# A change to a kernel

A Trainium2 kernel in raw Bass. Each change is traced through the code before it is run; then its result is given, and at the end why.

## The inputs

The reference program's inputs, by name, type and shape:

~~~text
dense_ctx: float32 [512, 16]
ids: int32 [512, 39]
tbl_0: float32 [125000, 16]
tbl_1: float32 [125000, 16]
tbl_2: float32 [1250, 16]
tbl_3: float32 [1250, 16]
tbl_4: float32 [12500, 16]
tbl_5: float32 [1000, 16]
tbl_6: float32 [1250, 16]
tbl_7: float32 [125000, 16]
tbl_8: float32 [1000, 16]
tbl_9: float32 [1000, 16]
tbl_10: float32 [1000, 16]
tbl_11: float32 [1250, 16]
tbl_12: float32 [1250, 16]
tbl_13: float32 [1250, 16]
tbl_14: float32 [1250, 16]
tbl_15: float32 [1250, 16]
tbl_16: float32 [12500, 16]
tbl_17: float32 [1000, 16]
tbl_18: float32 [12500, 16]
tbl_19: float32 [1000, 16]
tbl_20: float32 [1250, 16]
tbl_21: float32 [125000, 16]
tbl_22: float32 [125000, 16]
tbl_23: float32 [125000, 16]
tbl_24: float32 [1250, 16]
tbl_25: float32 [125000, 16]
tbl_26: float32 [125000, 16]
tbl_27: float32 [1000, 16]
tbl_28: float32 [125000, 16]
tbl_29: float32 [12500, 16]
tbl_30: float32 [12500, 16]
tbl_31: float32 [1000, 16]
tbl_32: float32 [1250, 16]
tbl_33: float32 [12500, 16]
tbl_34: float32 [12500, 16]
tbl_35: float32 [125000, 16]
tbl_36: float32 [1250, 16]
tbl_37: float32 [125000, 16]
tbl_38: float32 [1250, 16]
W_top1: float32 [400, 512]
b_top1: float32 [512]
W_top2: float32 [512, 256]
b_top2: float32 [256]
W_top3: float32 [256, 1]
L0_rec_W0: float32 [128, 1521]
L0_rec_b0: float32 [128]
L0_rec_W1: float32 [128, 4992]
L0_rec_b1: float32 [128]
L0_rec_W2: float32 [128, 4992]
L0_rec_b2: float32 [128]
~~~

## The kernel

This version passes the check below.

~~~python
from contextlib import ExitStack
import concourse.bass as bass
from concourse import mybir
F32 = mybir.dt.float32
F32R = mybir.dt.float32r
I32 = mybir.dt.int32
ALU = mybir.AluOpType
ACT = mybir.ActivationFunctionType
AX = mybir.AxisListType
P = 128
BATCH, FIELDS, DIM, HID = 512, 39, 16, 128
CTX = 16
TOP1, TOP2 = 512, 256
TILE_B = P // DIM
TILES = 4
GROUP_B = TILE_B * TILES
GROUP_N = P * TILES
GROUPS = BATCH // GROUP_B
NT = GROUPS * TILES
QUARTERS = P // GROUP_B
PER_Q = -(-FIELDS // QUARTERS)
SHORT_Q = FIELDS - PER_Q * (QUARTERS - 1)
COLS = QUARTERS * PER_Q
REPS, CHUNKS = 3, 7
ROWS = REPS * FIELDS
LAST_ROWS = 2 * FIELDS
HALF = (FIELDS - 1) // 2
BANK_F = 4
BANKS = -(-FIELDS // BANK_F)
LAST_F = FIELDS - BANK_F * (BANKS - 1)
RING = 5
GRAM = FIELDS + 1
ACT_SCALES = (1, 3, 5, 7, 9)
DVE_SCALES = (0, 2, 4, 6, 8)
POOL_SUMS = ((1, 3), (5,), (7,))
DVE_SUMS = ((0, 2), (4,), (6,), (8,))
N_ACT, N_DVE = len(ACT_SCALES), len(DVE_SCALES)
PRODUCTS = TILES * N_ACT
assert N_ACT == N_DVE
N_POOL_SUM, N_CHAIN, N_TAIL = len(POOL_SUMS), len(DVE_SUMS), 4
PAIR_SLOTS = ((1, 2), (1, 3), (1, 4), (2, 0), (2, 1), (2, 3), (2, 4))
LAYER0_SLOTS = ((1, 9), (2, 1), (2, 3), (2, 5), (2, 7), (3, 0), (3, 2))
EARLY = 4
def fields_of(m):
    return BANK_F if m < BANKS - 1 else LAST_F
def tower(nc, dense_ctx, ids, table, bases, W_top1, b_top1, W_top2, b_top2, W_top3,
          W0, b0, W1, b1, W2, b2, out):
    ctx = ExitStack()
    with ctx:
        def sb(name, shape, dt=F32):
            return ctx.enter_context(nc.sbuf_tensor(name, shape, dt))
        def pb(name):
            return ctx.enter_context(nc.psum_tensor(name, [P, 512], F32))
        def sem(name):
            return ctx.enter_context(nc.semaphore(name))
        ident = sb("ident", [P, P])
        mask = sb("mask", [P, TILE_B])
        ids_all = sb("ids_all", [P, GROUPS, PER_Q], I32)
        base = sb("base", [P, PER_Q], I32)
        idx = [sb(f"idx{u}", [P, PER_Q], I32) for u in range(2)]
        emb = [sb(f"emb{u}", [P, PER_Q, DIM]) for u in range(2)]
        embq = [sb(f"embq{u}", [P, DIM, PER_Q]) for u in range(2)]
        embt = [sb(f"embt{u}", [GROUP_B, DIM, COLS]) for u in range(2)]
        x0t = [sb(f"x0t{u}", [P, TILES, COLS]) for u in range(2)]
        x0t3 = sb("x0t3", [P, TILES, ROWS])
        x0r = sb("x0r", [ROWS, GROUP_N])
        late = sb("late", [P, CHUNKS * GROUP_N])
        x1h = [sb(f"x1h{u}", [P, GROUP_N], F32R) for u in range(2)]
        x1l = [sb(f"x1l{u}", [P, GROUP_N], F32R) for u in range(2)]
        w0t = sb("w0t", [ROWS, CHUNKS, HID])
        w1h = sb("w1h", [P, FIELDS * HID], F32R)
        w1l = sb("w1l", [P, FIELDS * HID], F32R)
        w2t = sb("w2t", [P, FIELDS, HID])
        prod = [sb(f"prod{m}", [P, BANK_F * HID]) for m in range(BANKS)]
        acc_d = [sb(f"acc_d{u}", [P, BANK_F * HID]) for u in range(2)]
        acc_p = [sb(f"acc_p{u}", [P, BANK_F * HID]) for u in range(2)]
        x2t = [sb(f"x2t{u}", [P, HID]) for u in range(2)]
        bdiag = [sb(f"bdiag{u}", [P, TILE_B, GRAM]) for u in range(2)]
        gram = sb("gram", [P, GRAM, BATCH])
        z0raw = sb("z0raw", [P, BATCH])
        b0c = sb("b0c", [P, 1])
        b2c = sb("b2c", [P, 1])
        b0s = sb("b0s", [P, 1])
        b2s = sb("b2s", [P, 1])
        wt3 = sb("wt3", [P, TOP2 // P])
        bt1 = sb("bt1", [P, TOP1 // P])
        bt2 = sb("bt2", [P, TOP2 // P])
        dctx = sb("dctx", [P, BATCH // P, CTX])
        yrow = x0r[0:1, :]
        flat = gram[:, :, :].rearrange("p c b -> p (c b)")
        w1raw = flat[:, 0:FIELDS * HID]
        w2raw = flat[:, 5120:5120 + FIELDS * HID]
        w0raw = flat[:, 10240:10240 + FIELDS * FIELDS]
        w0sym = flat[:, 12288:12288 + CHUNKS * ROWS]
        pairs = late[0:ROWS, :].rearrange("p (c n) -> p c n", c=CHUNKS)
        wt1 = late[:, 0:3 * TOP1].rearrange("p (c n) -> p c n", c=3)
        wt2 = late[:, 3 * TOP1:3 * TOP1 + TOP1 // P * TOP2].rearrange("p (c n) -> p c n", n=TOP2)
        wt1c = late[0:CTX, 5 * GROUP_N:6 * GROUP_N]
        dctxt = late[0:CTX, 6 * GROUP_N:7 * GROUP_N]
        z0s, z2s = prod[0], prod[1]
        h1 = [prod[2 + c] for c in range(TOP1 // P)]
        h2 = [prod[6 + c] for c in range(TOP2 // P)]
        x0d = nc.dram_tensor("x0_scratch", [2, 2 * FIELDS, GROUP_N], F32, kind="Internal").ap()
        yb = [pb(f"yb{i}") for i in range(RING)]
        p0 = pb("p0")
        pt = pb("pt")
        pg = pb("pg")
        ids_in = sem("ids_in")
        idx_ready = sem("idx_ready")
        gathered = [sem(f"gathered{u}") for u in range(2)]
        embq_ready = sem("embq_ready")
        embt_in = sem("embt_in")
        weights_in = sem("weights_in")
        w2_in = sem("w2_in")
        small_in = sem("small_in")
        b1_in = sem("b1_in")
        dense_in = sem("dense_in")
        consts = sem("consts")
        w0_sym = sem("w0_sym")
        w_turned = sem("w_turned")
        w_hi = sem("w_hi")
        w_lo = sem("w_lo")
        columns_free = sem("columns_free")
        x0t_in = sem("x0t_in")
        x0t3_ready = sem("x0t3_ready")
        x0_turned = sem("x0_turned")
        x0r_ready = sem("x0r_ready")
        x0d_out = sem("x0d_out")
        rolled_in = [sem(f"rolled_in{h}") for h in range(2)]
        pairs_ready = sem("pairs_ready")
        l0_done = sem("l0_done")
        x1h_ready = sem("x1h_ready")
        x1l_ready = sem("x1l_ready")
        z0_ready = sem("z0_ready")
        bank_ready = sem("bank_ready")
        act_scaled = sem("act_scaled")
        dve_scaled = sem("dve_scaled")
        pool_summed = sem("pool_summed")
        chain_summed = sem("chain_summed")
        tail_summed = sem("tail_summed")
        bdiag_ready = sem("bdiag_ready")
        gram_done = sem("gram_done")
        gram_copied = sem("gram_copied")
        z2_done = sem("z2_done")
        z_ready = sem("z_ready")
        ctx_turned = sem("ctx_turned")
        bias_ready = sem("bias_ready")
        h1_done = sem("h1_done")
        h1_ready = sem("h1_ready")
        h2_done = sem("h2_done")
        h2_ready = sem("h2_ready")
        y_done = sem("y_done")
        y_ready = sem("y_ready")
        y_out = sem("y_out")
        def wait_scaled(eng, T, m):
            if m in ACT_SCALES:
                eng.wait_ge(act_scaled, T * N_ACT + ACT_SCALES.index(m) + 1)
            else:
                eng.wait_ge(dve_scaled, T * N_DVE + DVE_SCALES.index(m) + 1)
        def wait_product_free(eng, T, m):
            for k, ms in enumerate(POOL_SUMS):
                if m in ms:
                    eng.wait_ge(pool_summed, T * N_POOL_SUM + k + 1)
            for k, ms in enumerate(DVE_SUMS):
                if m in ms:
                    eng.wait_ge(chain_summed, T * N_CHAIN + k + 1)
            if m == BANKS - 1:
                eng.wait_ge(tail_summed, T * N_TAIL + 1)
        def at_least(T, n):
            return not isinstance(T, int) or T >= n
        W_BANKS = -(-FIELDS // 4)
        W0_BANKS = -(-CHUNKS // 4)
        TURNS = W0_BANKS + 2 * W_BANKS
        block = ctx.enter_context(nc.Block())
        @block.sync
        def _(sp):
            sp.dma_start(base[:, :], bases).then_inc(ids_in, 16)
            for h in range(QUARTERS):
                n = PER_Q if h < QUARTERS - 1 else SHORT_Q
                sp.dma_start(ids_all[h * GROUP_B:(h + 1) * GROUP_B, :, 0:n],
                             ids[:, h * PER_Q:h * PER_Q + n].rearrange("(g b) i -> b g i", b=GROUP_B)).then_inc(ids_in, 16)
            sp.dma_start(w0raw, W0).then_inc(weights_in, 16)
            sp.dma_start(w1raw, W1).then_inc(weights_in, 16)
            sp.dma_start(w2raw, W2).then_inc(w2_in, 16)
            sp.dma_start(dctx[:, :, :], dense_ctx.rearrange("(c p) n -> p c n", p=P)).then_inc(small_in, 16)
            with nc.allow_non_contiguous_dma(reason="a few bias columns"):
                sp.dma_start(wt3[:, :], W_top3.rearrange("(c p) n -> p (c n)", p=P)).then_inc(small_in, 16)
                sp.dma_start(bt1[:, :], b_top1.rearrange("(c p) -> p c", p=P)).then_inc(small_in, 16)
                sp.dma_start(bt2[:, :], b_top2.rearrange("(c p) -> p c", p=P)).then_inc(small_in, 16)
            def samples(g, u):
                for h in range(QUARTERS):
                    sp.dma_start(embt[u][:, :, h * PER_Q:(h + 1) * PER_Q],
                                 embq[u][h * GROUP_B:(h + 1) * GROUP_B, :, :]).then_inc(embt_in, 16)
            def columns(g, u):
                for t in range(TILES):
                    sp.dma_start(x0t[u][:, t, :], embt[u][t * TILE_B:(t + 1) * TILE_B, :, :]).then_inc(x0t_in, 16)
            def rolled(g, u):
                sp.wait_ge(x0r_ready, g + 1)
                sp.dma_start(x0d[u, :, :], x0r[0:2 * FIELDS, :]).then_inc(x0d_out, 16)
                sp.wait_ge(x0d_out, (g + 1) * 16)
                for h, (c0, c1) in enumerate(((0, EARLY), (EARLY, CHUNKS))):
                    for q in range(REPS):
                        n = c1 - c0 - (1 if q == REPS - 1 and c1 == CHUNKS else 0)
                        first = x0d[u, c0 + CHUNKS * q:c0 + CHUNKS * q + FIELDS, :]
                        row = first.ap[0][0]
                        src = bass.AP(first.tensor, first.offset, [[row, FIELDS], [row, n], [1, GROUP_N]])
                        sp.dma_start(pairs[q * FIELDS:(q + 1) * FIELDS, c0:c0 + n, :], src).then_inc(rolled_in[h], 16)
            def period(g, u, more=2):
                if more > 0:
                    if at_least(g, 1):
                        sp.wait_ge(act_scaled, g * PRODUCTS)
                        sp.wait_ge(dve_scaled, g * PRODUCTS)
                        sp.wait_ge(bdiag_ready, g * PRODUCTS)
                        sp.sem_inc(columns_free, 1)
                    sp.wait_ge(embt_in, (g + 2) * (16 * QUARTERS))
                    columns(g + 1, 1 - u)
                    rolled(g + 1, 1 - u)
                if more > 1:
                    sp.wait_ge(embq_ready, g + 3)
                    samples(g + 2, u)
            sp.wait_ge(embq_ready, 1)
            samples(0, 0)
            sp.wait_ge(embt_in, 16 * QUARTERS)
            columns(0, 0)
            rolled(0, 0)
            sp.wait_ge(embq_ready, 2)
            samples(1, 1)
            period(0, 0)
            period(1, 1)
            with sp.Fori(1, GROUPS // 2 - 1) as it:
                period(it * 2, 0)
                period(it * 2 + 1, 1)
            period(GROUPS - 2, 0, 1)
            sp.wait_ge(l0_done, GROUPS)
            sp.dma_start(wt1, W_top1[0:3 * P, :].rearrange("(c p) n -> p c n", p=P)).then_inc(dense_in, 16)
            sp.dma_start(wt1c, W_top1[3 * P:3 * P + CTX, :]).then_inc(dense_in, 16)
            sp.dma_start(wt2, W_top2.rearrange("(c p) n -> p c n", p=P)).then_inc(dense_in, 16)
            sp.wait_ge(y_ready, 1)
            sp.dma_start(out.rearrange("b n -> n b"), yrow).then_inc(y_out, 16)
            sp.wait_ge(y_out, 16)
        @block.gpsimd
        def _(pool):
            def rows_of(g, u):
                pool.tensor_tensor(idx[u][:, 0:SHORT_Q], ids_all[:, g, 0:SHORT_Q] if isinstance(g, int) else
                                   ids_all[:, bass.ds(g, 1), 0:SHORT_Q].rearrange("p g i -> p (g i)"),
                                   base[:, 0:SHORT_Q], ALU.add).then_inc(idx_ready, 1)
                n = (QUARTERS - 1) * GROUP_B
                pool.tensor_tensor(idx[u][0:n, SHORT_Q:PER_Q], ids_all[0:n, g, SHORT_Q:PER_Q] if isinstance(g, int) else
                                   ids_all[0:n, bass.ds(g, 1), SHORT_Q:PER_Q].rearrange("p g i -> p (g i)"),
                                   base[0:n, SHORT_Q:PER_Q], ALU.add).then_inc(idx_ready, 1)
            def gather(u, i):
                n = P if i < SHORT_Q else (QUARTERS - 1) * GROUP_B
                pool.indirect_dma_start(emb[u][0:n, i, :], None, table[:, :],
                                        bass.IndirectOffsetOnAxis(idx[u][0:n, i:i + 1], 0)).then_inc(gathered[u], 16)
            for u in range(2):
                pool.memset(emb[u][:, :, :], 0.0).then_inc(consts, 1)
            pool.wait_ge(consts, 2)
            pool.wait_ge(ids_in, 16 * (1 + QUARTERS))
            for u in range(2):
                rows_of(u, u)
                pool.wait_ge(idx_ready, 2 * (u + 1))
                for i in range(PER_Q):
                    gather(u, i)
            pool.memset(ident[:, :], 1.0).then_inc(consts, 1)
            pool.memset(mask[:, :], 1.0).then_inc(consts, 1)
            pool.wait_ge(consts, 3)
            pool.affine_select(out=ident[:, :], in_=ident[:, :], compare_op=ALU.is_equal, fill=0.0,
                               base=0, pattern=[[-1, P]], channel_multiplier=1).then_inc(consts, 1)
            pool.wait_ge(consts, 5)
            pool.affine_select(out=mask[:, :], in_=mask[:, :], compare_op=ALU.is_ge, fill=0.0,
                               base=0, pattern=[[-DIM, TILE_B]], channel_multiplier=1).then_inc(consts, 1)
            pool.wait_ge(consts, 6)
            pool.affine_select(out=mask[:, :], in_=mask[:, :], compare_op=ALU.is_ge, fill=0.0,
                               base=DIM - 1, pattern=[[DIM, TILE_B]], channel_multiplier=-1).then_inc(consts, 1)
            pool.wait_ge(consts, 7)
            for u in range(2):
                pool.tensor_copy(bdiag[u][:, :, FIELDS], mask[:, :]).then_inc(consts, 1)
            def tile(g, t, u):
                T = g * TILES + t
                if at_least(T, 2):
                    pool.wait_ge(gram_done, T - 1)
                pool.tensor_tensor(bdiag[t % 2][:, :, 0:FIELDS],
                                   mask[:, :, None].to_broadcast([P, TILE_B, FIELDS]),
                                   x0t[u][:, t, None, 0:FIELDS].to_broadcast([P, TILE_B, FIELDS]),
                                   ALU.mult).then_inc(bdiag_ready, N_ACT)
            def sums(g, t, k):
                T = g * TILES + t
                acc = acc_p[t % 2]
                for m in POOL_SUMS[k]:
                    wait_scaled(pool, T, m)
                if k == 0:
                    if at_least(T, 2):
                        pool.wait_ge(tail_summed, (T - 2) * N_TAIL + 2)
                    a, b = (prod[m][:, :] for m in POOL_SUMS[0])
                    pool.tensor_tensor(acc[:, :], a, b, ALU.add).then_inc(pool_summed, 1)
                else:
                    pool.wait_ge(pool_summed, T * N_POOL_SUM + k)
                    pool.tensor_tensor(acc[:, :], acc[:, :], prod[POOL_SUMS[k][0]][:, :],
                                       ALU.add).then_inc(pool_summed, 1)
            def period(g, u, more):
                pool.wait_ge(x0t_in, (g + 1) * (16 * TILES))
                todo = list(range(PER_Q)) if more else []
                if more:
                    pool.wait_ge(embq_ready, g + 1)
                for t in range(TILES):
                    tile(g, t, u)
                    if more and t == 0:
                        rows_of(g + 2, u)
                    for s in range(N_POOL_SUM):
                        if more and t == 0 and s == 0:
                            pool.wait_ge(idx_ready, 2 * (g + 3))
                        sums(g, t, s)
                        if todo:
                            gather(u, todo.pop(0))
            period(0, 0, True)
            period(1, 1, True)
            with pool.Fori(1, GROUPS // 2 - 1) as it:
                period(it * 2, 0, True)
                period(it * 2 + 1, 1, True)
            period(GROUPS - 2, 0, False)
            period(GROUPS - 1, 1, False)
        @block.scalar
        def _(act):
            with nc.allow_non_contiguous_dma(reason="a few bias columns"):
                act.dma_start(b0c[:, :], b0.rearrange("(p n) -> p n", n=1)).then_inc(small_in, 16)
                act.dma_start(b2c[:, :], b2.rearrange("(p n) -> p n", n=1)).then_inc(small_in, 16)
            act.dma_start(prod[BANKS - 1][:, LAST_F * HID:BANK_F * HID],
                          b1.rearrange("(a h) -> a h", a=1).to_broadcast([P, HID])).then_inc(b1_in, 16)
            for n in range(W0_BANKS + W_BANKS):
                act.wait_ge(w_turned, n + 1)
                if n < W0_BANKS:
                    for i in range(4 * n, min(4 * n + 4, CHUNKS)):
                        rows = ROWS if i < CHUNKS - 1 else LAST_ROWS
                        op = act.activation(w0t[0:rows, i, :], yb[n % RING][0:rows, (i % 4) * HID:(i % 4 + 1) * HID], ACT.Copy)
                    op.then_inc(w_hi, 1)
                else:
                    j = 4 * (n - W0_BANKS)
                    w = min(4, FIELDS - j) * HID
                    act.activation(w1h[:, j * HID:j * HID + w], yb[n % RING][:, 0:w], ACT.Copy).then_inc(w_hi, 1)
            act.wait_ge(small_in, 16 * 6)
            act.activation(b0s[:, :], b0c[:, :], ACT.Copy, scale=float(DIM)).then_inc(bias_ready, 1)
            act.activation(b2s[:, :], b2c[:, :], ACT.Copy, scale=float(DIM)).then_inc(bias_ready, 1)
            def copy_fields(g):
                act.wait_ge(x0_turned, g + 1)
                if at_least(g, 1):
                    act.wait_ge(pairs_ready, g * CHUNKS)
                act.activation(x0r[:, :], pt[0:ROWS, :], ACT.Copy).then_inc(x0r_ready, 1)
            def dims_outside(g, half_g, u):
                act.wait_ge(gathered[u], (half_g + 1) * (16 * PER_Q))
                if at_least(g, 2):
                    act.wait_ge(embt_in, (g - 1) * (16 * QUARTERS))
                act.activation(embq[u][:, :, :], emb[u][:, :, :].rearrange("p i d -> p d i"),
                               ACT.Copy).then_inc(embq_ready, 1)
            def three_times(g, u):
                act.wait_ge(x0t_in, (g + 1) * (16 * TILES))
                if at_least(g, 1):
                    act.wait_ge(x0_turned, g)
                act.activation(x0t3[:, :, :].rearrange("p t (r j) -> p t r j", r=REPS),
                               x0t[u][:, :, None, 0:FIELDS].to_broadcast([P, TILES, REPS, FIELDS]),
                               ACT.Copy).then_inc(x0t3_ready, 1)
            def high_part(g, u):
                act.wait_ge(l0_done, g + 1)
                if at_least(g, 2):
                    act.wait_ge(bank_ready, (g - 1) * (TILES * BANKS))
                act.activation(x1h[u][:, :], p0[:, :], ACT.Identity, bias=b0c[:, :]).then_inc(x1h_ready, 1)
            def copy_gram(T):
                act.wait_ge(gram_done, T + 1)
                act.activation(gram[:, :, bass.ds(T * TILE_B, TILE_B)],
                               pg[:, 0:TILE_B * GRAM].rearrange("p (b c) -> p c b", c=GRAM),
                               ACT.Copy).then_inc(gram_copied, 1)
            def scale(g, t, u, m):
                T = g * TILES + t
                act.wait_ge(bank_ready, T * BANKS + m + 1)
                if at_least(T, 1):
                    wait_product_free(act, T - 1, m)
                for i in range(fields_of(m)):
                    j = BANK_F * m + i
                    op = act.activation(prod[m][:, i * HID:(i + 1) * HID], yb[m % RING][:, i * HID:(i + 1) * HID],
                                        ACT.Copy, scale=x0t[u][:, t, j:j + 1])
                op.then_inc(act_scaled, 1)
            def period(g, half_g, u, more):
                for t in range(TILES):
                    T = g * TILES + t
                    for n, m in enumerate(ACT_SCALES):
                        scale(g, t, u, m)
                        if more > 0 and (t, n) == (0, 2):
                            three_times(g + 1, 1 - u)
                        if more > 0 and (t, n) == (0, 4):
                            copy_fields(g + 1)
                        if more > 0 and (t, n) == (3, 1):
                            high_part(g + 1, 1 - u)
                        if more > 1 and (t, n) == (3, 4):
                            dims_outside(g + 2, half_g + 1, u)
                        if n == 1 and at_least(T, 2):
                            copy_gram(T - 2)
            dims_outside(0, 0, 0)
            dims_outside(1, 0, 1)
            three_times(0, 0)
            copy_fields(0)
            high_part(0, 0)
            period(0, 0, 0, 2)
            period(1, 0, 1, 2)
            with act.Fori(1, GROUPS // 2 - 1) as it:
                period(it * 2, it, 0, 2)
                period(it * 2 + 1, it, 1, 2)
            period(GROUPS - 2, GROUPS // 2 - 1, 0, 1)
            period(GROUPS - 1, GROUPS // 2 - 1, 1, 0)
            copy_gram(NT - 2)
            copy_gram(NT - 1)
            act.wait_ge(ctx_turned, 1)
            act.activation(dctxt, pt[0:CTX, :], ACT.Copy).then_inc(z_ready, 1)
            act.wait_ge(z0_ready, GROUPS)
            act.wait_ge(pool_summed, NT * N_POOL_SUM)
            act.wait_ge(tail_summed, NT * N_TAIL)
            act.activation(z0s[:, :], z0raw[:, :], ACT.Identity, bias=b0s[:, :]).then_inc(z_ready, 1)
            act.wait_ge(z2_done, 1)
            act.activation(z2s[:, :], p0[:, :], ACT.Identity, bias=b2s[:, :]).then_inc(z_ready, 1)
            for c in range(TOP1 // P):
                act.wait_ge(h1_done, c + 1)
                act.activation(h1[c][:, :], yb[c][:, :], ACT.Relu, bias=bt1[:, c:c + 1]).then_inc(h1_ready, 1)
            for c in range(TOP2 // P):
                act.wait_ge(h2_done, c + 1)
                act.activation(h2[c][:, :], (pt, pg)[c][:, :], ACT.Relu, bias=bt2[:, c:c + 1]).then_inc(h2_ready, 1)
            act.wait_ge(y_done, 1)
            act.activation(yrow, p0[0:1, :], ACT.Copy).then_inc(y_ready, 1)
        @block.vector
        def _(dve):
            dve.wait_ge(weights_in, 32)
            step = FIELDS + 1
            def cut(at, n):
                return w0raw[:, at:at + step * (n - 1) + 1:step]
            for s in range(HALF + 1):
                at = (s % CHUNKS) * ROWS + (s // CHUNKS) * FIELDS
                n = FIELDS - s
                if s == 0:
                    dve.tensor_copy(w0sym[:, at:at + FIELDS], cut(0, FIELDS)).then_inc(w0_sym, 1)
                else:
                    dve.tensor_tensor(w0sym[:, at:at + n], cut(s, n), cut(FIELDS * s, n), ALU.add).then_inc(w0_sym, 1)
                    dve.tensor_tensor(w0sym[:, at + n:at + FIELDS], cut(step * n + s - FIELDS, s),
                                      cut(step * n + FIELDS * (s - FIELDS), s), ALU.add).then_inc(w0_sym, 1)
            for n in range(W0_BANKS, TURNS):
                k = n - W0_BANKS
                j = 4 * (k % W_BANKS)
                w = min(4, FIELDS - j) * HID
                dve.wait_ge(w_turned, n + 1)
                if k < W_BANKS:
                    dve.wait_ge(w_hi, n + 1)
                    dve.tensor_tensor(w1l[:, j * HID:j * HID + w], yb[n % RING][:, 0:w],
                                      w1h[:, j * HID:j * HID + w].bitcast(F32), ALU.subtract).then_inc(w_lo, 1)
                else:
                    dve.tensor_copy(w2t[:, j:j + w // HID, :].rearrange("p j h -> p (j h)"),
                                    yb[n % RING][:, 0:w]).then_inc(w_lo, 1)
            def pair_chunk(g, c):
                rows = ROWS if c < CHUNKS - 1 else LAST_ROWS
                if c == 0:
                    dve.wait_ge(x0r_ready, g + 1)
                if c in (0, EARLY):
                    dve.wait_ge(rolled_in[c // EARLY], (g + 1) * (16 * REPS))
                dve.tensor_tensor(pairs[0:rows, c, :], pairs[0:rows, c, :], x0r[0:rows, :],
                                  ALU.mult).then_inc(pairs_ready, 1)
            def low_part(g, u):
                dve.wait_ge(x1h_ready, g + 1)
                dve.scalar_tensor_tensor(out=x1l[u][:, :], in0=p0[:, :], scalar=b0c[:, :],
                                         in1=x1h[u][:, :].bitcast(F32), op0=ALU.add,
                                         op1=ALU.subtract).then_inc(x1l_ready, 1)
            def sum_dims(g):
                dve.wait_ge(l0_done, g + 1)
                dve.tensor_reduce(z0raw[:, bass.ds(g * GROUP_B, GROUP_B)],
                                  p0[:, :].rearrange("p (b d) -> p b d", d=DIM), AX.X,
                                  ALU.add).then_inc(z0_ready, 1)
            def scale(g, t, u, m):
                T = g * TILES + t
                n = fields_of(m)
                dve.wait_ge(bank_ready, T * BANKS + m + 1)
                if at_least(T, 1):
                    wait_product_free(dve, T - 1, m)
                dve.tensor_tensor(prod[m][:, 0:n * HID].rearrange("p (j h) -> p j h", h=HID),
                                  yb[m % RING][:, 0:n * HID].rearrange("p (j h) -> p j h", h=HID),
                                  x0t[u][:, t, BANK_F * m:BANK_F * m + n, None].to_broadcast([P, n, HID]),
                                  ALU.mult).then_inc(dve_scaled, 1)
            def chain_sum(g, t, k):
                T = g * TILES + t
                acc = acc_d[t % 2]
                for m in DVE_SUMS[k]:
                    wait_scaled(dve, T, m)
                if k == 0:
                    if at_least(T, 2):
                        dve.wait_ge(tail_summed, (T - 1) * N_TAIL)
                    a, b = (prod[m][:, :] for m in DVE_SUMS[0])
                    dve.tensor_tensor(acc[:, :], a, b, ALU.add).then_inc(chain_summed, 1)
                else:
                    dve.wait_ge(chain_summed, T * N_CHAIN + k)
                    dve.tensor_tensor(acc[:, :], acc[:, :], prod[DVE_SUMS[k][0]][:, :],
                                      ALU.add).then_inc(chain_summed, 1)
            def tail_sum(T, p, k):
                acc = acc_d[p]
                if k == 0:
                    dve.wait_ge(chain_summed, (T + 1) * N_CHAIN)
                    wait_scaled(dve, T, BANKS - 1)
                    dve.tensor_tensor(acc[:, :], acc[:, :], prod[BANKS - 1][:, :], ALU.add).then_inc(tail_summed, 1)
                    return
                dve.wait_ge(tail_summed, T * N_TAIL + k)
                if k == 1:
                    dve.wait_ge(pool_summed, (T + 1) * N_POOL_SUM)
                    dve.tensor_tensor(acc[:, :], acc[:, :], acc_p[p][:, :], ALU.add).then_inc(tail_summed, 1)
                elif k == 2:
                    dve.tensor_tensor(acc[:, 0:2 * HID], acc[:, 0:2 * HID], acc[:, 2 * HID:4 * HID],
                                      ALU.add).then_inc(tail_summed, 1)
                else:
                    if at_least(T, 2):
                        dve.wait_ge(gram_done, T - 1)
                    dve.tensor_tensor(x2t[p][:, :], acc[:, 0:HID], acc[:, HID:2 * HID],
                                      ALU.add).then_inc(tail_summed, 1)
            def period(g, u, more):
                for t in range(TILES):
                    T = g * TILES + t
                    for n, m in enumerate(DVE_SCALES):
                        scale(g, t, u, m)
                        if n > 0:
                            chain_sum(g, t, n - 1)
                        if n < N_TAIL and at_least(T, 1):
                            tail_sum(T - 1, (t + 1) % 2, n)
                        if more:
                            if (t, n) in PAIR_SLOTS:
                                pair_chunk(g + 1, PAIR_SLOTS.index((t, n)))
                            if (t, n) == (3, 2):
                                low_part(g + 1, 1 - u)
                            if (t, n) == (3, 3):
                                sum_dims(g + 1)
            for c in range(CHUNKS):
                pair_chunk(0, c)
            low_part(0, 0)
            sum_dims(0)
            dve.wait_ge(b1_in, 16)
            period(0, 0, True)
            period(1, 1, True)
            with dve.Fori(1, GROUPS // 2 - 1) as it:
                period(it * 2, 0, True)
                period(it * 2 + 1, 1, True)
            period(GROUPS - 2, 0, True)
            period(GROUPS - 1, 1, False)
            for k in range(N_TAIL):
                tail_sum(NT - 1, (NT - 1) % 2, k)
        @block.tensor
        def _(pe):
            pe.wait_ge(consts, 9)
            pe.wait_ge(w0_sym, 2 * HALF + 1)
            def wait_bank(n):
                if n < W0_BANKS + RING:
                    if n >= RING:
                        pe.wait_ge(w_hi, n - RING + 1)
                else:
                    pe.wait_ge(w_lo, n - RING - W0_BANKS + 1)
            for n in range(TURNS):
                if n >= RING:
                    wait_bank(n)
                if n == W0_BANKS + W_BANKS:
                    pe.wait_ge(w2_in, 16)
                if n < W0_BANKS:
                    for i in range(4 * n, min(4 * n + 4, CHUNKS)):
                        rows = ROWS if i < CHUNKS - 1 else LAST_ROWS
                        op = pe.transpose(yb[n % RING][0:rows, (i % 4) * HID:(i % 4 + 1) * HID],
                                          w0sym[:, i * ROWS:i * ROWS + rows], ident[:, :])
                else:
                    raw = w1raw if n < W0_BANKS + W_BANKS else w2raw
                    j0 = 4 * ((n - W0_BANKS) % W_BANKS)
                    for j in range(j0, min(j0 + 4, FIELDS)):
                        op = pe.transpose(yb[n % RING][:, (j - j0) * HID:(j - j0 + 1) * HID],
                                          raw[:, j * HID:(j + 1) * HID], ident[:, :])
                op.then_inc(w_turned, 1)
            def turn_fields(g, u):
                pe.wait_ge(x0t3_ready, g + 1)
                if at_least(g, 1):
                    pe.wait_ge(x0r_ready, g)
                for t in range(TILES):
                    op = pe.transpose(pt[0:ROWS, t * P:(t + 1) * P], x0t3[:, t, :], ident[:, :])
                op.then_inc(x0_turned, 1)
            def layer0(g, c):
                if c == 0 and at_least(g, 1):
                    pe.wait_ge(x1h_ready, g)
                    pe.wait_ge(x1l_ready, g)
                    pe.wait_ge(z0_ready, g)
                rows = ROWS if c < CHUNKS - 1 else LAST_ROWS
                pe.wait_ge(pairs_ready, g * CHUNKS + c + 1)
                op = pe.matmul(p0[:, :], w0t[0:rows, c, :], pairs[0:rows, c, :],
                               start=(c == 0), stop=(c == CHUNKS - 1))
                if c == CHUNKS - 1:
                    op.then_inc(l0_done, 1)
            def gram_product(T, p):
                pe.wait_ge(tail_summed, (T + 1) * N_TAIL)
                pe.wait_ge(bdiag_ready, (T + 1) * N_ACT)
                if at_least(T, 1):
                    pe.wait_ge(gram_copied, T)
                pe.matmul(pg[:, 0:TILE_B * GRAM], x2t[p][:, :],
                          bdiag[p][:, :, :].rearrange("p b c -> p (b c)"),
                          start=True, stop=True).then_inc(gram_done, 1)
            def layer1_bank(g, t, u, m):
                T = g * TILES + t
                if m >= RING:
                    wait_scaled(pe, T, m - RING)
                elif at_least(T, 1):
                    wait_scaled(pe, T - 1, m + BANKS - RING)
                w = fields_of(m) * HID
                at = BANK_F * m * HID
                cols = slice(t * P, (t + 1) * P)
                hi, lo = x1h[u][:, cols], x1l[u][:, cols]
                pe.matmul(yb[m % RING][:, 0:w], hi, w1h[:, at:at + w], start=True, stop=False)
                pe.matmul(yb[m % RING][:, 0:w], hi, w1l[:, at:at + w], start=False, stop=False)
                pe.matmul(yb[m % RING][:, 0:w], lo, w1h[:, at:at + w], start=False,
                          stop=True).then_inc(bank_ready, 1)
            def period(g, u, more):
                pe.wait_ge(x1h_ready, g + 1)
                pe.wait_ge(x1l_ready, g + 1)
                for t in range(TILES):
                    T = g * TILES + t
                    for m in range(BANKS):
                        layer1_bank(g, t, u, m)
                        if m == 2 and at_least(T, 2):
                            gram_product(T - 2, t % 2)
                        if m == 8 and t == 0 and more:
                            turn_fields(g + 1, 1 - u)
                        if (t, m) in LAYER0_SLOTS and more:
                            layer0(g + 1, LAYER0_SLOTS.index((t, m)))
            turn_fields(0, 0)
            pe.wait_ge(w_hi, W0_BANKS)
            for c in range(CHUNKS):
                layer0(0, c)
            pe.wait_ge(w_hi, W0_BANKS + W_BANKS)
            pe.wait_ge(w_lo, 2 * W_BANKS)
            period(0, 0, True)
            period(1, 1, True)
            with pe.Fori(1, GROUPS // 2 - 1) as it:
                period(it * 2, 0, True)
                period(it * 2 + 1, 1, True)
            period(GROUPS - 2, 0, True)
            period(GROUPS - 1, 1, False)
            pe.wait_ge(small_in, 16 * 6)
            pe.wait_ge(x0r_ready, GROUPS)
            for c in range(BATCH // P):
                op = pe.transpose(pt[0:CTX, c * P:(c + 1) * P], dctx[:, c, :], ident[:, :])
            op.then_inc(ctx_turned, 1)
            gram_product(NT - 2, 0)
            gram_product(NT - 1, 1)
            pe.wait_ge(gram_copied, NT)
            for j in range(FIELDS):
                op = pe.matmul(p0[:, :], w2t[:, j, :], gram[:, j, :], start=(j == 0), stop=(j == FIELDS - 1))
            op.then_inc(z2_done, 1)
            pe.wait_ge(z_ready, 2)
            pe.wait_ge(dense_in, 16 * 3)
            for c in range(TOP1 // P):
                wait_scaled(pe, NT - 1, BANKS - RING + c)
                cols = slice(c * P, (c + 1) * P)
                pe.matmul(yb[c][:, :], wt1[:, 0, cols], z0s[:, :], start=True, stop=False)
                pe.matmul(yb[c][:, :], wt1[:, 1, cols], gram[:, FIELDS, :], start=False, stop=False)
                pe.matmul(yb[c][:, :], wt1c[:, cols], dctxt, start=False, stop=False)
            pe.wait_ge(z_ready, 3)
            for c in range(TOP1 // P):
                pe.matmul(yb[c][:, :], wt1[:, 2, c * P:(c + 1) * P], z2s[:, :], start=False,
                          stop=True).then_inc(h1_done, 1)
            for c in range(TOP1 // P):
                pe.wait_ge(h1_ready, c + 1)
                for o in range(TOP2 // P):
                    op = pe.matmul((pt, pg)[o][:, :], wt2[:, c, o * P:(o + 1) * P], h1[c][:, :],
                                   start=(c == 0), stop=(c == TOP1 // P - 1))
                    if c == TOP1 // P - 1:
                        op.then_inc(h2_done, 1)
            for c in range(TOP2 // P):
                pe.wait_ge(h2_ready, c + 1)
                op = pe.matmul(p0[0:1, :], wt3[:, c:c + 1], h2[c][:, :], start=(c == 0), stop=(c == TOP2 // P - 1))
            op.then_inc(y_done, 1)
_REST = ["W_top1", "b_top1", "W_top2", "b_top2", "W_top3", "L0_rec_W0", "L0_rec_b0",
         "L0_rec_W1", "L0_rec_b1", "L0_rec_W2", "L0_rec_b2"]
def kernel(**inputs):
    import numpy as _np
    import concourse.bacc as _bacc
    from concourse import mybir as _mybir
    from concourse.bass_utils import run_bass_kernel_spmd as _run
    nc = _bacc.Bacc("TRN2", target_bir_lowering=False, num_devices=1,
                     dynamic_dma_scratch_size=8192)
    arrays, aps = {}, {}
    tables = [_np.asarray(inputs[f"tbl_{j}"]) for j in range(FIELDS)]
    begins = [0]
    for t in tables[:-1]:
        begins.append(begins[-1] + t.shape[0])
    begins += [0] * (COLS - FIELDS)
    laid = {"table": _np.concatenate(tables, axis=0),
            "bases": _np.repeat(_np.array(begins, _np.int32).reshape(QUARTERS, PER_Q), GROUP_B, axis=0)}
    for name in ["dense_ctx", "ids", "table", "bases"] + _REST:
        a = _np.ascontiguousarray(laid[name] if name in laid else inputs[name])
        arrays[f"in_{name}_dram"] = a
        aps[name] = nc.dram_tensor(f"in_{name}_dram", a.shape, _mybir.dt.from_np(a.dtype),
                                   kind="ExternalInput").ap()
    out = nc.dram_tensor("out_0_dram", (BATCH, 1), _mybir.dt.float32, kind="ExternalOutput").ap()
    tower(nc, aps["dense_ctx"], aps["ids"], aps["table"], aps["bases"], *[aps[n] for n in _REST], out)
    r = _run(nc, [arrays], core_ids=[0])
    return r.results[0]["out_0_dram"]
~~~

## The check

Each version is built for the chip and then run in the instruction-level simulator with its race detector on. The run must end, and the outputs must be finite and agree with the reference within bounds. A version can fail by a data race, a semaphore race, a deadlock, NaN or inf, wrong values, a read of memory that it has not written, or a refusal by the build. The simulator fills memory that was never written with NaN and refuses most reads of bytes that still belong to an earlier tile.

## Change 1, to the kernel above

~~~diff
--- before.py
+++ after.py
@@ -30,16 +30,21 @@
 LAST_F = FIELDS - BANK_F * (BANKS - 1)
 RING = 5
 GRAM = FIELDS + 1
-ACT_SCALES = (1, 3, 5, 7, 9)
-DVE_SCALES = (0, 2, 4, 6, 8)
-POOL_SUMS = ((1, 3), (5,), (7,))
-DVE_SUMS = ((0, 2), (4,), (6,), (8,))
+ACT_SCALES = (1, 2, 4, 6, 7, 9)
+DVE_SCALES = (0, 3, 5, 8)
+POOL_SUMS = ((1, 2), (4,), (6,))
+DVE_SUMS = ((0, 3), (5,), (7,), (8,))
 N_ACT, N_DVE = len(ACT_SCALES), len(DVE_SCALES)
-PRODUCTS = TILES * N_ACT
-assert N_ACT == N_DVE
 N_POOL_SUM, N_CHAIN, N_TAIL = len(POOL_SUMS), len(DVE_SUMS), 4
-PAIR_SLOTS = ((1, 2), (1, 3), (1, 4), (2, 0), (2, 1), (2, 3), (2, 4))
-LAYER0_SLOTS = ((1, 9), (2, 1), (2, 3), (2, 5), (2, 7), (3, 0), (3, 2))
+CHAIN_AT = {4: 0, 6: 1, 8: 2}
+LAST_CHAIN_AT = 0
+TAIL_AT = {1: 0, 3: 1, 5: 2, 7: 3}
+GRAM_AT = 2
+PAIR_SLOTS = ((0, 6), (0, 8), (1, 2), (1, 6), (2, 0), (2, 4), (2, 8))
+LAYER0_SLOTS = ((1, 1), (1, 4), (1, 7), (2, 1), (2, 5), (2, 8), (3, 3))
+HIGH_SLOT, LOW_SLOT, Z0_SLOT = (3, 4), (3, 5), (3, 8)
+DIMS_SLOT, THREE_SLOT, TURN_SLOT, COPY_SLOT = (2, 1), (3, 1), (3, 5), (3, 7)
+GATHERS_AT_ONCE = 2
 EARLY = 4
 def fields_of(m):
     return BANK_F if m < BANKS - 1 else LAST_F
@@ -62,6 +67,7 @@
         embq = [sb(f"embq{u}", [P, DIM, PER_Q]) for u in range(2)]
         embt = [sb(f"embt{u}", [GROUP_B, DIM, COLS]) for u in range(2)]
         x0t = [sb(f"x0t{u}", [P, TILES, COLS]) for u in range(2)]
+        x0a = sb("x0a", [P, TILES, COLS])
         x0t3 = sb("x0t3", [P, TILES, ROWS])
         x0r = sb("x0r", [ROWS, GROUP_N])
         late = sb("late", [P, CHUNKS * GROUP_N])
@@ -120,7 +126,8 @@
         w_turned = sem("w_turned")
         w_hi = sem("w_hi")
         w_lo = sem("w_lo")
-        columns_free = sem("columns_free")
+        sp_waited = sem("sp_waited")
+        x0a_in = sem("x0a_in")
         x0t_in = sem("x0t_in")
         x0t3_ready = sem("x0t3_ready")
         x0_turned = sem("x0_turned")
@@ -191,9 +198,9 @@
                 for h in range(QUARTERS):
                     sp.dma_start(embt[u][:, :, h * PER_Q:(h + 1) * PER_Q],
                                  embq[u][h * GROUP_B:(h + 1) * GROUP_B, :, :]).then_inc(embt_in, 16)
-            def columns(g, u):
+            def columns(dst, g, u, done):
                 for t in range(TILES):
-                    sp.dma_start(x0t[u][:, t, :], embt[u][t * TILE_B:(t + 1) * TILE_B, :, :]).then_inc(x0t_in, 16)
+                    sp.dma_start(dst[:, t, :], embt[u][t * TILE_B:(t + 1) * TILE_B, :, :]).then_inc(done, 16)
             def rolled(g, u):
                 sp.wait_ge(x0r_ready, g + 1)
                 sp.dma_start(x0d[u, :, :], x0r[0:2 * FIELDS, :]).then_inc(x0d_out, 16)
@@ -205,26 +212,28 @@
                         row = first.ap[0][0]
                         src = bass.AP(first.tensor, first.offset, [[row, FIELDS], [row, n], [1, GROUP_N]])
                         sp.dma_start(pairs[q * FIELDS:(q + 1) * FIELDS, c0:c0 + n, :], src).then_inc(rolled_in[h], 16)
+            def prepare(g, u):
+                sp.wait_ge(embq_ready, g + 1)
+                samples(g, u)
+                if at_least(g, 1):
+                    sp.wait_ge(x0t3_ready, g)
+                    sp.sem_inc(sp_waited, 1)
+                sp.wait_ge(embt_in, (g + 1) * (16 * QUARTERS))
+                columns(x0a, g, u, x0a_in)
+                rolled(g, u)
             def period(g, u, more=2):
                 if more > 0:
                     if at_least(g, 1):
-                        sp.wait_ge(act_scaled, g * PRODUCTS)
-                        sp.wait_ge(dve_scaled, g * PRODUCTS)
-                        sp.wait_ge(bdiag_ready, g * PRODUCTS)
-                        sp.sem_inc(columns_free, 1)
-                    sp.wait_ge(embt_in, (g + 2) * (16 * QUARTERS))
-                    columns(g + 1, 1 - u)
-                    rolled(g + 1, 1 - u)
+                        sp.wait_ge(act_scaled, g * (TILES * N_ACT))
+                        sp.sem_inc(sp_waited, 1)
+                        sp.wait_ge(dve_scaled, g * (TILES * N_DVE))
+                        sp.wait_ge(bdiag_ready, g * (TILES * N_DVE))
+                    columns(x0t[1 - u], g + 1, 1 - u, x0t_in)
                 if more > 1:
-                    sp.wait_ge(embq_ready, g + 3)
-                    samples(g + 2, u)
-            sp.wait_ge(embq_ready, 1)
-            samples(0, 0)
-            sp.wait_ge(embt_in, 16 * QUARTERS)
-            columns(0, 0)
-            rolled(0, 0)
-            sp.wait_ge(embq_ready, 2)
-            samples(1, 1)
+                    prepare(g + 2, u)
+            prepare(0, 0)
+            columns(x0t[0], 0, 0, x0t_in)
+            prepare(1, 1)
             period(0, 0)
             period(1, 1)
             with sp.Fori(1, GROUPS // 2 - 1) as it:
@@ -282,7 +291,7 @@
                 pool.tensor_tensor(bdiag[t % 2][:, :, 0:FIELDS],
                                    mask[:, :, None].to_broadcast([P, TILE_B, FIELDS]),
                                    x0t[u][:, t, None, 0:FIELDS].to_broadcast([P, TILE_B, FIELDS]),
-                                   ALU.mult).then_inc(bdiag_ready, N_ACT)
+                                   ALU.mult).then_inc(bdiag_ready, N_DVE)
             def sums(g, t, k):
                 T = g * TILES + t
                 acc = acc_p[t % 2]
@@ -310,8 +319,9 @@
                         if more and t == 0 and s == 0:
                             pool.wait_ge(idx_ready, 2 * (g + 3))
                         sums(g, t, s)
-                        if todo:
-                            gather(u, todo.pop(0))
+                        for i in todo[:GATHERS_AT_ONCE]:
+                            gather(u, i)
+                        del todo[:GATHERS_AT_ONCE]
             period(0, 0, True)
             period(1, 1, True)
             with pool.Fori(1, GROUPS // 2 - 1) as it:
@@ -351,12 +361,12 @@
                     act.wait_ge(embt_in, (g - 1) * (16 * QUARTERS))
                 act.activation(embq[u][:, :, :], emb[u][:, :, :].rearrange("p i d -> p d i"),
                                ACT.Copy).then_inc(embq_ready, 1)
-            def three_times(g, u):
-                act.wait_ge(x0t_in, (g + 1) * (16 * TILES))
+            def three_times(g):
+                act.wait_ge(x0a_in, (g + 1) * (16 * TILES))
                 if at_least(g, 1):
                     act.wait_ge(x0_turned, g)
                 act.activation(x0t3[:, :, :].rearrange("p t (r j) -> p t r j", r=REPS),
-                               x0t[u][:, :, None, 0:FIELDS].to_broadcast([P, TILES, REPS, FIELDS]),
+                               x0a[:, :, None, 0:FIELDS].to_broadcast([P, TILES, REPS, FIELDS]),
                                ACT.Copy).then_inc(x0t3_ready, 1)
             def high_part(g, u):
                 act.wait_ge(l0_done, g + 1)
@@ -370,6 +380,8 @@
                                ACT.Copy).then_inc(gram_copied, 1)
             def scale(g, t, u, m):
                 T = g * TILES + t
+                if t == 0 and m == ACT_SCALES[0]:
+                    act.wait_ge(x0t_in, (g + 1) * (16 * TILES))
                 act.wait_ge(bank_ready, T * BANKS + m + 1)
                 if at_least(T, 1):
                     wait_product_free(act, T - 1, m)
@@ -381,23 +393,26 @@
             def period(g, half_g, u, more):
                 for t in range(TILES):
                     T = g * TILES + t
-                    for n, m in enumerate(ACT_SCALES):
-                        scale(g, t, u, m)
-                        if more > 0 and (t, n) == (0, 2):
-                            three_times(g + 1, 1 - u)
-                        if more > 0 and (t, n) == (0, 4):
-                            copy_fields(g + 1)
-                        if more > 0 and (t, n) == (3, 1):
+                    for m in range(BANKS):
+                        if m in ACT_SCALES:
+                            scale(g, t, u, m)
+                        if more > 0 and (t, m) == HIGH_SLOT:
                             high_part(g + 1, 1 - u)
-                        if more > 1 and (t, n) == (3, 4):
+                        if more > 1 and (t, m) == DIMS_SLOT:
                             dims_outside(g + 2, half_g + 1, u)
-                        if n == 1 and at_least(T, 2):
+                        if more > 1 and (t, m) == THREE_SLOT:
+                            three_times(g + 2)
+                        if more > 1 and (t, m) == COPY_SLOT:
+                            copy_fields(g + 2)
+                        if m == GRAM_AT and at_least(T, 2):
                             copy_gram(T - 2)
             dims_outside(0, 0, 0)
+            three_times(0)
+            copy_fields(0)
             dims_outside(1, 0, 1)
-            three_times(0, 0)
-            copy_fields(0)
+            three_times(1)
             high_part(0, 0)
+            copy_fields(1)
             period(0, 0, 0, 2)
             period(1, 0, 1, 2)
             with act.Fori(1, GROUPS // 2 - 1) as it:
@@ -471,6 +486,8 @@
             def scale(g, t, u, m):
                 T = g * TILES + t
                 n = fields_of(m)
+                if t == 0 and m == DVE_SCALES[0]:
+                    dve.wait_ge(x0t_in, (g + 1) * (16 * TILES))
                 dve.wait_ge(bank_ready, T * BANKS + m + 1)
                 if at_least(T, 1):
                     wait_product_free(dve, T - 1, m)
@@ -478,9 +495,8 @@
                                   yb[m % RING][:, 0:n * HID].rearrange("p (j h) -> p j h", h=HID),
                                   x0t[u][:, t, BANK_F * m:BANK_F * m + n, None].to_broadcast([P, n, HID]),
                                   ALU.mult).then_inc(dve_scaled, 1)
-            def chain_sum(g, t, k):
-                T = g * TILES + t
-                acc = acc_d[t % 2]
+            def chain_sum(T, p, k):
+                acc = acc_d[p]
                 for m in DVE_SUMS[k]:
                     wait_scaled(dve, T, m)
                 if k == 0:
@@ -514,19 +530,21 @@
             def period(g, u, more):
                 for t in range(TILES):
                     T = g * TILES + t
-                    for n, m in enumerate(DVE_SCALES):
-                        scale(g, t, u, m)
-                        if n > 0:
-                            chain_sum(g, t, n - 1)
-                        if n < N_TAIL and at_least(T, 1):
-                            tail_sum(T - 1, (t + 1) % 2, n)
-                        if more:
-                            if (t, n) in PAIR_SLOTS:
-                                pair_chunk(g + 1, PAIR_SLOTS.index((t, n)))
-                            if (t, n) == (3, 2):
-                                low_part(g + 1, 1 - u)
-                            if (t, n) == (3, 3):
-                                sum_dims(g + 1)
+                    for m in range(BANKS):
+                        if m in DVE_SCALES:
+                            scale(g, t, u, m)
+                        if m == LAST_CHAIN_AT and at_least(T, 1):
+                            chain_sum(T - 1, (t + 1) % 2, N_CHAIN - 1)
+                        if m in CHAIN_AT:
+                            chain_sum(T, t % 2, CHAIN_AT[m])
+                        if m in TAIL_AT and at_least(T, 1):
+                            tail_sum(T - 1, (t + 1) % 2, TAIL_AT[m])
+                        if more and (t, m) in PAIR_SLOTS:
+                            pair_chunk(g + 1, PAIR_SLOTS.index((t, m)))
+                        if more and (t, m) == LOW_SLOT:
+                            low_part(g + 1, 1 - u)
+                        if more and (t, m) == Z0_SLOT:
+                            sum_dims(g + 1)
             for c in range(CHUNKS):
                 pair_chunk(0, c)
             low_part(0, 0)
@@ -539,6 +557,7 @@
                 period(it * 2 + 1, 1, True)
             period(GROUPS - 2, 0, True)
             period(GROUPS - 1, 1, False)
+            chain_sum(NT - 1, (NT - 1) % 2, N_CHAIN - 1)
             for k in range(N_TAIL):
                 tail_sum(NT - 1, (NT - 1) % 2, k)
         @block.tensor
@@ -568,7 +587,7 @@
                         op = pe.transpose(yb[n % RING][:, (j - j0) * HID:(j - j0 + 1) * HID],
                                           raw[:, j * HID:(j + 1) * HID], ident[:, :])
                 op.then_inc(w_turned, 1)
-            def turn_fields(g, u):
+            def turn_fields(g):
                 pe.wait_ge(x0t3_ready, g + 1)
                 if at_least(g, 1):
                     pe.wait_ge(x0r_ready, g)
@@ -588,7 +607,7 @@
                     op.then_inc(l0_done, 1)
             def gram_product(T, p):
                 pe.wait_ge(tail_summed, (T + 1) * N_TAIL)
-                pe.wait_ge(bdiag_ready, (T + 1) * N_ACT)
+                pe.wait_ge(bdiag_ready, (T + 1) * N_DVE)
                 if at_least(T, 1):
                     pe.wait_ge(gram_copied, T)
                 pe.matmul(pg[:, 0:TILE_B * GRAM], x2t[p][:, :],
@@ -615,25 +634,26 @@
                     T = g * TILES + t
                     for m in range(BANKS):
                         layer1_bank(g, t, u, m)
-                        if m == 2 and at_least(T, 2):
+                        if m == GRAM_AT and at_least(T, 2):
                             gram_product(T - 2, t % 2)
-                        if m == 8 and t == 0 and more:
-                            turn_fields(g + 1, 1 - u)
-                        if (t, m) in LAYER0_SLOTS and more:
+                        if (t, m) == TURN_SLOT and more > 1:
+                            turn_fields(g + 2)
+                        if (t, m) in LAYER0_SLOTS and more > 0:
                             layer0(g + 1, LAYER0_SLOTS.index((t, m)))
-            turn_fields(0, 0)
+            turn_fields(0)
             pe.wait_ge(w_hi, W0_BANKS)
             for c in range(CHUNKS):
                 layer0(0, c)
+            turn_fields(1)
             pe.wait_ge(w_hi, W0_BANKS + W_BANKS)
             pe.wait_ge(w_lo, 2 * W_BANKS)
-            period(0, 0, True)
-            period(1, 1, True)
+            period(0, 0, 2)
+            period(1, 1, 2)
             with pe.Fori(1, GROUPS // 2 - 1) as it:
-                period(it * 2, 0, True)
-                period(it * 2 + 1, 1, True)
-            period(GROUPS - 2, 0, True)
-            period(GROUPS - 1, 1, False)
+                period(it * 2, 0, 2)
+                period(it * 2 + 1, 1, 2)
+            period(GROUPS - 2, 0, 1)
+            period(GROUPS - 1, 1, 0)
             pe.wait_ge(small_in, 16 * 6)
             pe.wait_ge(x0r_ready, GROUPS)
             for c in range(BATCH // P):
~~~

### Trace

1. Hunks in diff order.
- Constants: ACT now scales banks 1,2,4,6,7,9 and DVE scales 0,3,5,8. The sum groups and all slot tables are new.
- `x0a`: a new SBUF tile of 4·40·4 = 640 bytes per partition.
- Semaphores: `columns_free` goes; `sp_waited` and `x0a_in` come.
- SP: `columns` takes a destination and a semaphore. `prepare` does samples, columns into `x0a`, then `rolled`. `period` issues columns into `x0t`, then `prepare(g + 2, u)`.
- Pool: `bdiag_ready` rises by N_DVE, and gathers go two at a time.
- ACT: `three_times` reads `x0a`, `scale` waits on `x0t_in`, and slots run by bank.
- DVE: `scale` waits on `x0t_in`, and the last chain sum moves into the next tile.
- PE: `turn_fields` runs two groups ahead, and `more` is now 2, 1 or 0.

2. Sizes are GROUPS = 16, TILES = 4, QUARTERS = 4, PER_Q = 10, COLS = 40, BANKS = 10. Space in bytes per partition: ident to idx 1304, emb and embq 2560, embt 5120, x0t 1280, x0a 640, x0t3 1872, x0r 2048, late 14336, x1h and x1l 8192, w0t 3584, w1h, w1l and w2t 59904, prod 20480, acc_d and acc_p 8192, x2t 1024, bdiag 2560, gram 81920, z0raw 2048, small ones 304. The sum is 217368. The active 229376 less the kernel's scratch of 8192 is 221184. About 3.8 KB remains before alignment padding, so it fits.

3. Partition of banks: {1,2,4,6,7,9} and {0,3,5,8} cover 0 to 9 once. The sums (1,2),4,6 on Pool, (0,3),5,7,8 on DVE, and 9 in the tail cover each product once. The bias part of `prod[9]` is still only read, because bank 9 writes 3·128 columns.

4. Does the delayed chain sum break acc_d or the counts? In tile T, DVE runs scale 0, chain(T-1,3) as increment 4T, tail(T-1,0) at bank 1, scale 3, tail 1, chain(T,0) as 4T+1 at bank 4, chain(T,1) at 6, tail 3 at 7, and chain(T,2) at 8. The tail's first wait, `(T + 1) * N_CHAIN`, is met for T-1 by 4T. Product 8 is rewritten at bank 8, behind the wait for 4T, which was issued at bank 0. chain(T,0) waits for tails through T-2, the last users of that accumulator. After the loop, `chain_sum(NT - 1, ...)` supplies the last value, 256, before the tail. This closes.

5. Ring and cross waits: ACT's bank 7 of T waits for chain_summed 4(T-1)+3, made at bank 8 of tile T-1. Its bank 9 waits for tail(T-1,0), made at bank 1 of T. PE gram_product(T-2) needs tail(T-2,3), made at bank 7 of T-1. `bdiag_ready` rises by 4, and its waits are (T+1)·4 and 16g. No cycle appears.

6. Are p0, pairs, x0r and pt safe two groups ahead? copy_fields(g+2) at (3,7) follows high_part(g+1) at (3,4), which waits for `l0_done` g+2. The new `x0r_ready` therefore shows that layer 0 has finished with pairs before `rolled` overwrites it. layer0(g+1) ends at (3,3), before high_part needs it. turn_fields(g+2) waits for `x0r_ready` g+2, so pt has been copied. In the prologue, ACT's order high_part(0), copy_fields(1) gives the same protection. For deadlock: dims_outside(g+2) at (2,1) lets SP run prepare, which feeds `x0a` for three_times at (3,1) and then PE at (3,5). That chain goes forward.

7. `x0a` overwrite: prepare(g) waits for `x0t3_ready` g before columns into `x0a`. three_times(g-1) waited for `x0a_in` 64g, so earlier increments are all in. Both the tile and its semaphore are closed by `sp.wait_ge(x0t3_ready, g)`.

8. embt reuse: samples(g+2,u) overwrites embt[u], which the x0t columns of g read. It waits for `embq_ready` g+3. ACT gives that at (2,1) of period g, after `act.wait_ge(x0t_in, (g + 1) * (16 * TILES))` in its first scale. The tie is only as good as that `x0t_in` wait.

9. Can that `x0t_in` wait be met by other increments? SP issues columns(x0t[0],0), four DMAs of 16 each, towards 64. It then runs prepare(1,1), and period(0,0) issues columns(x0t[1],1), towards 128. At g=0 the `at_least(g, 1)` block is skipped. What stands between is `embq_ready` 2, `x0t3_ready` 1, `embt_in` 128, `x0r_ready` 2 and `x0d_out` 32. On ACT, the work behind these is dims_outside(1), three_times(0) and copy_fields(1), all before period(0). three_times now waits for `x0a_in`, so none of it has waited for `x0t_in` 64. PE's turns and DVE's pair chunks do not touch `x0t_in` either. No wait on `x0t_in` stands between group 0's columns and the issue of group 1's on the same semaphore.

10. Does SP's queue order close it? The Trainium skill's DMA page says completion is not FIFO per issuing engine. It also says that with two DMAs in flight on one semaphore, a wait can pass on the later one's early completions. So `x0t_in` ≥ 64 on ACT, DVE and Pool may be credited with increments of group 1. The question stays open.

11. Middle trip, g=6. Period 5 issued columns for 6, towards 448. Period 6 waits for act_scaled 144, dve_scaled 96 and bdiag_ready 96, all of which finish group 5 and imply only `x0t_in` 384. prepare(7) in period 5 waited for `embq_ready` 8 and `x0r_ready` 8, which ACT makes at (2,1) and (3,7) of its period 5, before the group 6 scale. SP then issues columns for 7 with no wait for group 6's `x0t_in` total behind it. The first that has one behind it, `embq_ready` 9, comes after the issue. The gap recurs up to the last columns, g=14 for group 15.

12. In the version before, `rolled(g)` directly followed columns(g) and waited for `x0r_ready`. That came through three_times, which waited for `x0t_in` (g+1)·64, so every columns batch was proved landed before the next. The move of three_times to `x0a` removed that link, and no line replaces it for `x0t_in`.

13. Forecast: capacity, sums, pairs and `x0a` close. The fault met first is the shared count on `x0t_in`, already present between groups 0 and 1 at the waits for 64. It lies in the ordering itself, whatever the timings, and a detector should report it as a semaphore race. A data race ranks second.

Verdict before the run: it fails with a semaphore race (chance of passing: 8 in 100).

### Result

The version failed with a semaphore race.

~~~text
SemaphoreRace: SP (I-108) increments semaphore 118:x0t_in from 64 to 80 and is not ordered after Pool (I-352)'s wait for it >= 64, which can be met by SP (I-83) (incremented it to 16), SP (I-84) (incremented it to 32), SP (I-85) (incremented it to 48), SP (I-86) (incremented it to 64) and also by SP (I-84) (incremented it to 32), SP (I-85) (incremented it to 48), SP (I-86) (incremented it to 64) and this update: on hardware the wait may pass after either.
~~~

## Trying a fix

Steps 9, 11 and 12 found this: SP I-108 is group 1's first column copy, raising `x0t_in` from 64 to 80, unordered against group 0's I-83 to I-86, which Pool I-352 awaits. SP must prove each batch landed before issuing the next; one wait in `period` covers every group.

~~~diff
--- before.py
+++ after.py
@@ -224,4 +224,5 @@
             def period(g, u, more=2):
                 if more > 0:
+                    sp.wait_ge(x0t_in, (g + 1) * (16 * TILES))
                     if at_least(g, 1):
                         sp.wait_ge(act_scaled, g * (TILES * N_ACT))
~~~

Before group g+1's copies, exactly g+1 batches of 64 have been issued, so the new wait demands all of them and orders later increments after every one that ACT, DVE or Pool counts. It also proves that `embt[u]` was read before `samples(g + 2, u)`. Those copies depend on nothing issued later, so no cycle arises. No memory is added. The remaining risk is a second fault hidden in the deeper `x0a` pipeline or the moved sums, which the recount does not show. Chance of passing: 88 in 100.

The patched version passed the check.

The run confirms that the wait on all `g + 1` batches removes the race and brings no deadlock; the patched version was not run on a chip. It cures the fault. "SP must prove each batch landed before issuing the next" is too strong: a semaphore for each `x0t` buffer, counted by its own waiters, would also do.

## Why change 1 failed

An increment that a wait did not count is safe when it is ordered after the wait, or after the increments that the wait counted. The check enforces this. The Trainium skill's DMA page gives the reason: completion is not FIFO per issuing engine. Before the change, `rolled` waited behind a `three_times` that waited on `x0t_in`.

The trace in hindsight. Step 9 decided it, and step 12 correctly names the lost protection. Step 11's counts of 144, 96, 384 and 448 hold when recounted. The tie left conditional in step 8 holds in the patched version, where SP itself waits for group g's `x0t_in` total before `prepare(g + 2, u)`. The gap that step 11 finds at later groups was not reported separately, since the failing run named groups 0 and 1.

To carry over. When a change moves a consumer's wait from one DMA semaphore to another, check whether that wait also kept successive DMA batches on the old semaphore apart. If the second batch can now be in flight before the first has landed and before the wait has passed, a wait for the first batch's total does not prove that the first batch has landed.
